# Moving the attention output mix of the second query half from the Vector engine to GpSimd, with a shifted schedule for the router work

A Trainium2 kernel in raw Bass, reviewed for correctness before it was run.

## The reference

~~~python
import numpy as np
import jax
import jax.numpy as jnp
def _softmax(x, axis=-1):
    return jax.nn.softmax(x, axis=axis)
def _gelu(x):
    return jax.nn.gelu(x, approximate=True)
def _silu(x):
    return jax.nn.silu(x)
def _sigmoid(x):
    return jax.nn.sigmoid(x)
def _layernorm(x, axis=-1, eps=1e-05):
    m = jnp.mean(x, axis=axis, keepdims=True)
    v = jnp.var(x, axis=axis, keepdims=True)
    return (x - m) / jnp.sqrt(v + eps)
def _scatter_add(tgt, idx, src, axis=0):
    return tgt.at[idx].add(src)
def _segment_sum(src, seg, n):
    return jax.ops.segment_sum(src, seg, n)
kernel_name = 'mk_seq_preln_d1_jaxref_r8_412ad1'
def setup_inputs(seed: int=0):
    np.random.seed(seed)
    _w = jnp.asarray
    def _L0_attn_setup():
        import jax, jax.numpy as jnp
        import numpy as np
        HIDDEN = 256
        N_HEADS = 16
        HEAD_DIM = HIDDEN // N_HEADS
        def rotate_half(x):
            x1, x2 = jnp.split(x, 2, axis=-1)
            return jnp.concatenate([-x2, x1], axis=-1)
        key = jax.random.key(seed)
        k0, k1, k2, k3, k4 = jax.random.split(key, 5)
        B, S = (1, 256)
        scale = 1.0 / np.sqrt(HIDDEN)
        return {'hidden_states': jax.random.normal(k0, (B, S, HIDDEN), dtype=jnp.float32), 'Wq': jax.random.normal(k1, (HIDDEN, HIDDEN), dtype=jnp.float32) * scale, 'Wk': jax.random.normal(k2, (HIDDEN, HIDDEN), dtype=jnp.float32) * scale, 'Wv': jax.random.normal(k3, (HIDDEN, HIDDEN), dtype=jnp.float32) * scale, 'Wo': jax.random.normal(k4, (HIDDEN, HIDDEN), dtype=jnp.float32) * scale, 'gate': jnp.zeros((1, N_HEADS, 1, 1), dtype=jnp.float32)}
    _L0_attn_in = _L0_attn_setup()
    def _L0_ffn_setup():
        import jax, jax.numpy as jnp
        import numpy as np
        B, S, H, F, E, K = (2, 128, 256, 688, 8, 2)
        key = jax.random.key(seed)
        k0, k1, k2, k3, k4 = jax.random.split(key, 5)
        x = jax.random.normal(k0, (B, S, H), dtype=jnp.float32)
        router_w = jax.random.normal(k1, (E, H), dtype=jnp.float32) * 0.02
        gate_w = jax.random.normal(k2, (E, F, H), dtype=jnp.float32) * 0.02
        up_w = jax.random.normal(k3, (E, F, H), dtype=jnp.float32) * 0.02
        down_w = jax.random.normal(k4, (E, H, F), dtype=jnp.float32) * 0.02
        return {'x': x, 'router_w': router_w, 'gate_w': gate_w, 'up_w': up_w, 'down_w': down_w}
    _L0_ffn_in = _L0_ffn_setup()
    _d = {'L0_attn_hidden_states': _L0_attn_in['hidden_states'], 'L0_attn_Wq': _L0_attn_in['Wq'], 'L0_attn_Wk': _L0_attn_in['Wk'], 'L0_attn_Wv': _L0_attn_in['Wv'], 'L0_attn_Wo': _L0_attn_in['Wo'], 'L0_attn_gate': _L0_attn_in['gate'], 'L0_ffn_router_w': _L0_ffn_in['router_w'], 'L0_ffn_gate_w': _L0_ffn_in['gate_w'], 'L0_ffn_up_w': _L0_ffn_in['up_w'], 'L0_ffn_down_w': _L0_ffn_in['down_w']}
    _x0 = _d['L0_attn_hidden_states']
    _d['L0_attn_hidden_states'] = jax.random.normal(jax.random.fold_in(jax.random.key(seed), 1), (1, 1024, 256), dtype=_x0.dtype)
    del _x0
    return _d
def reference(L0_attn_hidden_states, L0_attn_Wq, L0_attn_Wk, L0_attn_Wv, L0_attn_Wo, L0_attn_gate, L0_ffn_router_w, L0_ffn_gate_w, L0_ffn_up_w, L0_ffn_down_w):
    def _L0_attn_ref(hidden_states, Wq, Wk, Wv, Wo, gate):
        import jax, jax.numpy as jnp
        import numpy as np
        HIDDEN = 256
        N_HEADS = 16
        HEAD_DIM = HIDDEN // N_HEADS
        def rotate_half(x):
            x1, x2 = jnp.split(x, 2, axis=-1)
            return jnp.concatenate([-x2, x1], axis=-1)
        B, S, H = hidden_states.shape
        q = hidden_states @ Wq.T
        k = hidden_states @ Wk.T
        v = hidden_states @ Wv.T
        inv_freq = 1.0 / 10000.0 ** (jnp.arange(0, H, 2, dtype=jnp.float32) / H)
        t = jnp.arange(S, dtype=jnp.float32)
        freqs = t[:, None] * inv_freq[None, :]
        emb = jnp.concatenate([freqs, freqs], axis=-1)[None]
        cos, sin = (jnp.cos(emb), jnp.sin(emb))
        q = q * cos + rotate_half(q) * sin
        k = k * cos + rotate_half(k) * sin
        def split_heads(x):
            return x.reshape(B, S, N_HEADS, HEAD_DIM).transpose(0, 2, 1, 3)
        q, k, v = (split_heads(q), split_heads(k), split_heads(v))
        k_feat = jax.nn.elu(k) + 1.0
        memory = jnp.einsum('bhsd,bhse->bhde', k_feat, v)
        norm_term = k_feat.sum(axis=2)
        q_feat = jax.nn.elu(q) + 1.0
        mem_out = jnp.einsum('bhsd,bhde->bhse', q_feat, memory)
        denom = jnp.einsum('bhsd,bhd->bhs', q_feat, norm_term)[..., None]
        mem_out = mem_out / denom
        scale = 1.0 / jnp.sqrt(jnp.float32(HEAD_DIM))
        scores = jnp.einsum('bhqd,bhkd->bhqk', q, k) * scale
        attn = jnp.einsum('bhqk,bhkd->bhqd', jax.nn.softmax(scores, axis=-1), v)
        g = jax.nn.sigmoid(gate)
        combined = g * mem_out + (1.0 - g) * attn
        combined = combined.transpose(0, 2, 1, 3).reshape(B, S, H)
        return combined @ Wo.T
    def _L0_ffn_ref(x, router_w, gate_w, up_w, down_w):
        import jax, jax.numpy as jnp
        import numpy as np
        B, S, H, F, E, K = (2, 128, 256, 688, 8, 2)
        b, s, h = x.shape
        xf = x.reshape(-1, h)
        logits = xf @ router_w.T
        top_v, top_i = jax.lax.top_k(logits, K)
        probs = jax.nn.softmax(top_v.astype(jnp.float32), axis=-1).astype(logits.dtype)
        combine = jnp.sum(jax.nn.one_hot(top_i, E, dtype=x.dtype) * probs[..., None], axis=1)
        g = jnp.einsum('th,efh->etf', xf, gate_w)
        u = jnp.einsum('th,efh->etf', xf, up_w)
        y = jnp.einsum('etf,ehf->eth', jax.nn.silu(g) * u, down_w)
        out = jnp.einsum('te,eth->th', combine, y)
        return out.reshape(b, s, h)
    x = L0_attn_hidden_states
    x = x + _L0_attn_ref(_layernorm(x, axis=-1), L0_attn_Wq, L0_attn_Wk, L0_attn_Wv, L0_attn_Wo, L0_attn_gate)
    x = x + _L0_ffn_ref(_layernorm(x, axis=-1), L0_ffn_router_w, L0_ffn_gate_w, L0_ffn_up_w, L0_ffn_down_w)
    return x
_drawn_inputs = setup_inputs
def setup_inputs(seed=0):
    import zlib
    import numpy as np
    out = dict(_drawn_inputs(seed))
    spreads = {'L0_attn_gate': (0.0, 0.8)}
    factors = {'L0_ffn_router_w': 3.276,
     'L0_ffn_gate_w': 2.879,
     'L0_ffn_up_w': 2.855,
     'L0_ffn_down_w': 2.86}
    for name, (base, spread) in spreads.items():
        noise = np.random.default_rng([zlib.crc32(name.encode()), seed]).standard_normal(out[name].shape)
        drawn = base * np.exp(spread * noise) if base else spread * noise
        out[name] = jnp.asarray(drawn.astype(out[name].dtype))
    for name, factor in factors.items():
        out[name] = (out[name] * factor).astype(out[name].dtype)
    return out
~~~

## The kernel before

This version passed the check below.

Parts that the change does not touch are left out, as marked.

~~~python
import math
from contextlib import ExitStack
import concourse.bass as bass
from concourse import mybir
from concourse.alu_op_type import AluOpType as ALU
import numpy as np
ACT = mybir.ActivationFunctionType
F32, BF16, U32, I32 = mybir.dt.float32, mybir.dt.bfloat16, mybir.dt.uint32, mybir.dt.int32
AX = mybir.AxisListType
P = 128
T, H, NH = 1024, 256, 16
HD = H // NH
TT, HB = T // P, H // P
HALF = T // 2
E, F, K = 8, 688, 2
FB = [P, P, P, P, 112, 64]
FO = [sum(FB[:i]) for i in range(len(FB))]
FK = FB[:5] + [96]
UR = 32
PER = P // UR
CAP = 2 * P + UR
ENDS = 3
TILES = ([("A", e) for e in range(E - ENDS)]
         + [t for m in range(E // PER) for t in [("B", PER * m + j) for j in range(PER)] + [("M", m)]]
         + [("A", e) for e in range(E - ENDS, E)])
NT = len(TILES)
GATED = [t for t in range(NT) if TILES[t][0] != "M"]
ROWS_IN = sorted(range(NT), key=lambda t: t - PER - 0.5 if TILES[t][0] == "M" else t)
WIDE = P + UR
NHID = 5
DIRECT = NT - ENDS
NY = 4
MORE = (T - CAP + P - 1) // P
NMORE = 16
NSLOT = (E * T) + P
ROW = H + 3
EPS = 1e-5
NQ = NH // 4
UNITS = 2 * NQ
STEPS = 32
GROUPS = 6
QPART = [0, 0, 1, 1, 0, 2]
KPART = [0, 1, 0, 1, 2, 0]
SROWS = GROUPS * HD
LEAD = 44
FIRST = 38
PEEL = 13
WAKE = 24
MINUS_ONES = float(np.array(0xBF80BF80, np.uint32).view(np.float32))
C_ID, C_MASK, C_TRI, C_LTI, C_J, C_IOTA = 0, 128, 256, 384, 448, 456
C_COUNT = C_IOTA + E
C_PAD = C_COUNT + NMORE
C_TOK = C_PAD + 1
C_LIST = C_TOK + TT
NCONST = C_LIST + E
# ... lines 56 to 73 left out
def block_kernel(nc, x_d, w_d, rope_d, const_d, gate_d, router_d, gu_d, dn_d, out_d):
    ctx = ExitStack()
    with ctx:
        WORDS = 53200
        mem = ctx.enter_context(nc.sbuf_tensor("mem", [P, WORDS], F32))
        psum = ctx.enter_context(nc.psum_tensor("psum", [P, 8, 512], F32))
# ... lines 80 to 89 left out
        G = 0
# ... lines 91 to 111 left out
        A = E * HB * 2 * F
# ... lines 113 to 208 left out
        xg_d = nc.dram_tensor("xg_d", [NSLOT, ROW], F32).ap()
        sum_d = nc.dram_tensor("sum_d", [T + P, H], F32).ap()
        def sem(name):
            return ctx.enter_context(nc.semaphore(name))
# ... lines 213 to 254 left out
        QK_IDX = [(0, 0), (1, 0), (0, 1), (1, 1)]
        QK_BANK = [4, 6, 0, 4]
        ONES_V = NQ * T * 3 // 4
        LIN_TURN = [(0, 0), (1, 0), (0, 1), (1, 1)]
        TURN_BANK, STATE_BANK = [6, 7, 4, 5], 6
# ... lines 260 to 263 left out
        ALL = STEPS * UNITS
# ... lines 265 to 272 left out
        LW = P + 8
        LIN = [list(range(g, min(g + 3, HB * TT))) for g in range(0, HB * TT, 3)]
        LIN_BANK = [4, 5, 6, 7, 6, 7]
        LAST_QUERY, TURN_STEP, STATE_STEP = [1, 3], [5, 7, 9, 11], list(range(13, 29))
        LIN_STEP, LIN_LATE = [35, 35, 37, 37], {1: 4, 3: 5}
        def bank(hf, idx):
            return (4, 6, 5, 4, 6, 7, 6, 6)[idx] if hf else 7
        TAIL = ALL - LEAD + 4
        LAST = STEPS * (UNITS - 1)
        FIRST_X = ALL - 14
        TURN, RETURN = 9, 15
        RETURNS = {NQ: 29, NQ + 1: STEPS, NQ + 2: RETURN}
        def has_seven(n):
            u, r = n // STEPS, n % STEPS
            return n >= PEEL and (r >= RETURNS.get(u, RETURN) or r < TURN - 2 and u != NQ + 2)
        RING, at_step = [], {4: -1, 5: -2, 7: -3}
        for n in range(TAIL):
            RING.append(min((b for b in at_step if b < 7 or has_seven(n)), key=lambda b: at_step[b]))
            at_step[RING[n]] = n
        def score_bank(n, t):
            if isinstance(n, int):
                return n % 4 if n >= TAIL else RING[n]
            assert all(RING[k + t] == RING[t + 2 * STEPS] for k in range(0, NQ // 2 * 2 * STEPS, 2 * STEPS)), t
            return RING[t]
        def steps_back(n, t):
            at = n if isinstance(n, int) else t + 2 * STEPS
            d = next((d for d in range(1, at + 1) if RING[at - d] == RING[at]), None)
            return None if d is None or RING[at] == 7 and d > 5 else d
        def last_in_seven(n, t):
            at = n if isinstance(n, int) else t + 2 * STEPS
            return n - next(d for d in range(at) if at - d < TAIL and RING[at - d] == 7)
        POST = {NQ * STEPS + n: w for n, w in {
            15: (0, "combT", 0), 16: (0, "copy", 0), 17: (0, "combT", 1), 18: (0, "copy", 1),
            19: (0, "wo", 0), 22: (0, "wo", 1),
            STEPS + 12: (0, "xn2T", 2), STEPS + 13: (0, "copy", 2), STEPS + 14: (0, "xn2T", 3),
            STEPS + 15: (0, "copy", 3), STEPS + 17: (0, "logits", 0),
            STEPS + 27: (0, "rank", 0),
            3 * STEPS + 13: (1, "combT", 0), 3 * STEPS + 15: (1, "copy", 0),
            3 * STEPS + 19: (1, "wo", 0), 3 * STEPS + 23: (1, "wo", 1)}.items()}
        SIDE = {NQ * STEPS + n: w for n, w in {
            21: ("add", 0), 23: ("stats", 0), 25: ("add", 1), 27: ("stats", 1), 29: ("stats", 2), 31: ("stats", 3),
            33: ("spread", 0), 35: ("norm", 0), 37: ("norm", 1), 39: ("norm", 2), 41: ("norm", 3),
            43: ("norm", 4), 45: ("norm", 5), 47: ("norm", 6), 49: ("norm", 7),
            STEPS + 19: ("best", 0), STEPS + 21: ("index", 0), STEPS + 23: ("chosen", 0),
            STEPS + 25: ("weights", 0), STEPS + 29: ("slots", 0), STEPS + 31: ("slots", 1),
            STEPS + 33: ("base", 0)}.items()}
        def shares(qd):
            return omg.rearrange("p (q j) -> p q j", q=NQ)[:, qd].unsqueeze(1).to_broadcast([P, 4, 4])
        def mixed(qd):
            return comb.rearrange("p n (q c) -> p q n c", q=NQ)[:, qd]
        def linear(qd, hf):
            return lin[:, 4 * hf:4 * hf + 4].rearrange("p n (q c) -> p q n c", q=NQ)[:, qd]
        def shared(t):
            return TILES[t][0] == "M"
        def experts(t):
            kind, e = TILES[t]
            return range(PER * e, PER * e + PER) if kind == "M" else (e,)
        def loads(x):
            return sum(PER if shared(ROWS_IN[n]) else 1 for n in range(x % 2, x + 1, 2))
        def hidT(slot):
            return hidT_first[:, slot] if slot < 3 else hidT_more[:, slot - 3]
        LATE = E - ENDS - 1
        def downs(g):
            own = (LATE, GATED.index(DIRECT - 2))
            start = GATED[g - 1] if g - 1 not in own else GATED[g]
            return range(start, GATED[g] if g not in own else GATED[g + 1])
        LAST_B = GATED.index(DIRECT - 2)
        def downs_between(g):
            return downs(g) if GATED[g] > DIRECT else downs(g)[:1] if g == LAST_B else ()
        def wide(g):
            return WIDE if TILES[GATED[g]][0] == "B" else P
        def hidden_of(t):
            kind, e = TILES[t]
            if kind != "M":
                return [GATED.index(t)]
            return [GATED.index(TILES.index(("B", n))) for n in experts(t)]
        def last_use(g):
            return max(t for t in range(NT) if g in hidden_of(t))
        def rows_behind(g):
            at = lambda n: ROWS_IN.index(GATED[n])
            return range(at(g) + 1, at(g + 1) + 1)
        def adds(t):
# ... lines 355 to 373 left out
        def _(sp):
# ... lines 375 to 450 left out
            sp.dma_start(sum_d[T:], x[:, 0]).then_inc(sum_init, 16)
            sp.wait_ge(v_staged, UNITS)
            sp.wait_ge(scattered[0], 16 * K * 4)
            load_xg(0)
# ... lines 455 to 489 left out
        def _(pool):
# ... lines 491 to 495 left out
            def reciprocal_root(c, n):
                pool.wait_ge(var_ready, n)
                nc.gpsimd.tensor_tensor(rstd[:, c], rstd[:, c], half_c[:, c], ALU.pow).then_inc(rstd_ready, 1)
            for g in range(4):
                c = slice(2 * g, 2 * g + 2)
                reciprocal_root(c, g + 1)
                if g < 3:
                    pool.wait_ge(rstd_ready, g + 1)
                    nc.gpsimd.tensor_tensor(shift[:, c], less[:, c], rstd[:, c], ALU.mult).then_inc(shift_ready, 1)
            pool.memset(v[:, :, :, P:].rearrange("p n b c -> p (n b) c"), 1.0).then_inc(ones_set, 1)
            pool.memset(vst.rearrange("p a n j c -> p (a n j c)"), 1.0).then_inc(ones_set, 1)
            pool.wait_ge(ones_set, 4)
            def stage_v(u, sl, qd):
                c = qd % 2 * 4 * HD
                src = v[:, :, qd // 2, c:c + 4 * HD].rearrange("p n (j c) -> p n j c", c=HD)
                nc.gpsimd.tensor_copy(vst[:, sl, :, :, 0:HD], src).then_inc(v_staged, 1)
            def fill(lo, hi):
                pool.dma_start(xg_d[lo:hi].rearrange("(n p) h -> p n h", p=P),
                               xn2[:, 0, 0:1].to_broadcast([P, (hi - lo) // P, ROW])).then_inc(xg_filled, 16)
            def other(i):
                w, hf = QK_IDX[i]
                m = (tmp, tmp_odd)[i % 2]
                pool.wait_ge(rope_mul, i + 1)
                nc.gpsimd.tensor_tensor((kT, qT)[w][:, 1, cols(hf)], m[:, 2], m[:, 3], ALU.add).then_inc(rope_1, 1)
            def feature(to, e, hf, n):
                c = cols(hf)
                pool.wait_ge(nexp_ready, n)
                nc.gpsimd.tensor_tensor(to[:, :, c], to[:, :, c], e, ALU.add).then_inc(feat_ready, 1)
            def last_queries():
                pool.wait_ge(rope_0, 3)
                pool.wait_ge(q_copied, 2)
                for k in range(2):
                    nc.gpsimd.tensor_tensor(tmp[:, 2 * k:2 * k + 2], q_raw,
                                            rope[:, k, cols(1)].unsqueeze(1).to_broadcast([P, HB, HALF]),
                                            ALU.mult).then_inc(rope_3, 1)
                pool.wait_ge(rope_3, 2)
                nc.gpsimd.tensor_tensor(qT[:, 0, cols(1)], tmp[:, 0], tmp[:, 3], ALU.subtract).then_inc(rope_0, 1)
                nc.gpsimd.tensor_tensor(qT[:, 1, cols(1)], tmp[:, 1], tmp[:, 2], ALU.add).then_inc(rope_1, 1)
            def rest(i):
                w, hf = QK_IDX[i]
# ... lines 536 to 557 left out
            for i in range(3):
                w, hf = QK_IDX[i]
                pool.wait_ge(mid_ready[1], i + 1)
                nc.gpsimd.tensor_tensor(parts[:, w, 2, 1, cols(hf)], resid_1[:, i], parts[:, w, 1, 1, cols(hf)],
                                        ALU.subtract).then_inc(lo_ready[1], 1)
            pool.wait_ge(v_ready, 4)
# ... lines 564 to 566 left out
            pool.wait_ge(hi_ready[2], 1)
            nc.gpsimd.tensor_tensor(resid_3, qT[:, :, c], parts[:, 1, 0, :, c], ALU.subtract).then_inc(res_ready[2], 1)
            pool.wait_ge(mid_ready[2], 1)
            nc.gpsimd.tensor_tensor(parts[:, 1, 2, :, c], resid_3, parts[:, 1, 1, :, c],
                                    ALU.subtract).then_inc(lo_ready[2], 1)
            for i, (lo, hi) in enumerate(((0, 8), (8, 16))):
                pool.wait_ge(lin_inv, 1)
                src, g = lin_raw[:, lo:hi], slice(lo, hi)
                nc.gpsimd.tensor_tensor(lin_g[:, g].rearrange("p (n b) h -> p n (b h)", b=HB),
                                        lin_r[:, g].rearrange("p (n b) h -> p n (b h)", b=HB),
                                        gate.unsqueeze(1).to_broadcast([P, (hi - lo) // HB, NH]),
                                        ALU.mult).then_inc(pool_step, 1)
                pool.wait_ge(pool_step, i + 1)
                nc.gpsimd.tensor_tensor(lin.rearrange("p n (b h c) -> p (n b) h c", b=HB, c=HD)[:, g],
                                        src[:, :, 0:P].rearrange("p g (h c) -> p g h c", c=HD),
                                        lin_g[:, g].unsqueeze(3).to_broadcast([P, hi - lo, 8, HD]),
                                        ALU.mult).then_inc(lin_scaled, 1)
            pool.wait_ge(lin_ps, len(LIN))
            def load_gate_up(e):
                pool.wait_ge(mrow_in, 64 * (e + 2))
                if e == NQ:
                    pool.wait_ge(q_in, queries_in(UNITS))
                for to, src in gate_up_pieces(gu[:, e], gu_d[:, e]):
                    pool.dma_start(to, src).then_inc(gu_in, 16)
            def mix(u):
                pool.wait_ge(oT_read, 4 * u + 1)
                nc.gpsimd.tensor_tensor(den_g, den_r, shares(u), ALU.mult).then_inc(oT_read, 1)
                pool.wait_ge(lin_scaled, 2)
                pool.wait_ge(oT_read, 4 * u + 3)
                nc.gpsimd.tensor_tensor(mixed(u), mixed(u), linear(u, 0), ALU.add).then_inc(oT_read, 1)
            FILLS = [(0,), (1, 2), (3, 4), (5, 6, 7)]
            pool.wait_ge(xg_set, 1)
            for u in range(NQ):
                load_gate_up(u)
                for e in FILLS[u]:
                    fill(e * T, (e + 1) * T)
                if u == NQ - 1:
                    fill(E * T, NSLOT)
                pool.wait_ge(av_ps, 8 * u + 8)
                stage_v(u + 2, u % 2, (u + 2) % NQ)
                mix(u)
            load_gate_up(NQ)
            def scatter(hf):
                pool.wait_ge(slot_ready, hf + 1)
                for n in range(4):
                    for k in range(K):
                        pool.indirect_dma_start(
                            out=xg_d, out_offset=bass.IndirectOffsetOnAxis(ap=slot[:, hf, k, n:n + 1], axis=0),
                            in_=xn2[:, n, k], in_offset=None).then_inc(scattered[hf], 16)
            def second_exp(hf):
                pool.wait_ge(top_ready, hf + 1)
                nc.gpsimd.tensor_tensor(pw_e, e_base, pw_d, ALU.pow).then_inc(pexp_ready, 1)
            reciprocal_root(slice(0, 4), 5)
            for u in (UNITS - 2, UNITS - 1):
                pool.wait_ge(av_ps, 8 * (u - 1))
                stage_v(u, u % 2, u % NQ)
                if u == UNITS - 2:
                    second_exp(0)
                    load_gate_up(NQ + 1)
            pool.wait_ge(xg_filled, 16 * (E + 1))
            scatter(0)
            load_gate_up(NQ + 2)
            def load_down(chunks):
                for c in chunks:
                    pool.dma_start(dn[0:FB[c], c], dn_d[FO[c]:FO[c] + FB[c]]).then_inc(dn_in, 16)
            def add_rows(t, k, to, done):
                pool.indirect_dma_start(
                    out=to, out_offset=bass.IndirectOffsetOnAxis(ap=token_y[:, t, k:k + 1], axis=0),
                    in_=yt[:, t % NY if t < NT else NY], in_offset=None, compute_op=ALU.add).then_inc(done, 16)
            def add_y(t):
                if t:
                    pool.wait_ge(y_added, 16 * adds(t - 1))
                if t == DIRECT:
                    pool.wait_ge(out_done, 16)
                pool.wait_ge(y_ready, t + 1)
                for k in range(K if shared(t) else 1):
                    if k:
                        pool.wait_ge(y_added, 16 * adds(t) - 16)
                    add_rows(t, k, sum_d if t < DIRECT else out_v, y_added)
            pool.wait_ge(sct_ps, LAST)
            load_down((0, 1, 2, 4))
            pool.wait_ge(sct_ps, ALL)
            pool.memset(dn[FB[5]:FK[5], 5], 0.0).then_inc(dn_set, 1)
            pool.wait_ge(dn_set, 1)
            load_down((3, 5))
            reciprocal_root(slice(4, 8), 6)
            second_exp(1)
            pool.wait_ge(lg_ps, 2)
            scatter(1)
            for to, src in gate_up_pieces(gu[:, E - 1], gu_d[:, E - 1]):
                pool.dma_start(to, src).then_inc(gu_in, 16)
            pool.wait_ge(sum_init, 48)
            for t in range(NT):
                add_y(t)
            pool.wait_ge(more_ready, 2)
            some = pool.value_load(more_i[0:1, 0:1], min_val=0, max_val=1)
            more = pool.value_load(more_i[0:1, 1:2], min_val=0, max_val=NMORE)
            with pool.If(some):
                pool.wait_ge(y_added, 16 * adds(NT - 1))
                for t in range(DIRECT, NT):
                    if t > DIRECT:
                        pool.wait_ge(more_again, 16 * (t - DIRECT))
                    add_rows(t, 0, sum_d, more_again)
                with pool.Fori(0, NMORE) as i:
                    with pool.If_lt(pool.to_reg(i), more):
                        pool.wait_ge(more_yt, i + 1)
# ... lines 673 to 675 left out
        def _(act):
# ... lines 677 to 683 left out
            def turned_xn(hf):
                for b in range(HB):
                    act.wait_ge(xnT_ps, 2 * hf + b + 1)
                    nc.scalar.copy(xnT[:, b, cols(hf)], psum[:, 2 * hf + b]).then_inc(xnT_ready, 1)
            normalise(0)
            normalise(1)
            act.wait_ge(w_in[0], 16)
            nc.scalar.copy(w_turned[:, 0, 0].rearrange("p (q r j) -> p q j r", r=HD, j=4),
                           wqkv[:, 0, 0].rearrange("p (q j r) -> p q j r", j=4, r=HD)).then_inc(w_turned_ready[0], 1)
            turned_xn(0)
            normalise(2)
            act.wait_ge(w_in[1], 16)
            nc.scalar.copy(w_turned[:, 1].rearrange("p b (q r j) -> p (b q) j r", r=HD, j=4),
                           wqkv[:, 1].rearrange("p b (q j r) -> p (b q) j r", j=4, r=HD)).then_inc(w_turned_ready[1], 1)
            turned_xn(1)
            act.wait_ge(gate_in, 16)
            nc.scalar.activation(gate_e, gate, ACT.Exp, scale=-1.0).then_inc(gexp_ready, 1)
            def hi_part(i, b):
                w, hf = QK_IDX[i]
                return nc.scalar.copy(parts[:, w, 0, b, cols(hf)], (kT, qT)[w][:, b, cols(hf)])
            def mid_part(i, b, src):
                w, hf = QK_IDX[i]
# ... lines 706 to 761 left out
            for b in range(HB):
                nc.scalar.copy(q_raw[:, b], psum[:, QK_BANK[3] + b]).then_inc(q_copied, 1)
            for i in range(2):
                turned_features(i)
# ... lines 766 to 786 left out
            def turned_copy(hf, n):
                if n < 2:
                    act.wait_ge(combT_ps, 2 * hf + n + 1)
                    nc.scalar.copy(combT[:, n], psum[:, bank(hf, n)]).then_inc(combT_ready, 1)
                else:
                    act.wait_ge(xn2T_ps, 2 * hf + n - 1)
                    nc.scalar.copy(xn2T[:, n - 2], psum[:, bank(hf, n + 2)]).then_inc(xn2T_ready, 1)
            def osb_copy(u, par):
                act.wait_ge(av_ps, 8 * u + 8)
                act.wait_ge(lin_scaled, 2)
                nc.scalar.copy(osb[:, par], psum[:, 6]).then_inc(osb_ready, 1)
            def steps(i, t):
                u, r, n = place(i, t)
# ... lines 800 to 870 left out
        def _(dve):
            V = nc.vector
# ... lines 873 to 877 left out
            def spreads(lo, hi, first=False):
# ... lines 879 to 881 left out
                if first:
                    V.tensor_scalar(less[:, lo:hi], mv[:, lo:hi, 0], -1.0, None, ALU.mult)
                V.tensor_scalar(rstd[:, lo:hi], mv[:, lo:hi, 1], EPS, None, ALU.add).then_inc(var_ready, 1)
            V.memset(ones_b, 1.0).then_inc(awake, 1)
            V.memset(max_ones[:, 0:ONES_V], MINUS_ONES).then_inc(kst_set, 1)
# ... lines 887 to 896 left out
            for n in (6, 7):
                V.tensor_scalar(xn[:, n], x[:, n], mv[:, n, 0:1], rstd[:, n:n + 1],
                                ALU.subtract, ALU.mult).then_inc(xn_ready[1], 1)
            dve.wait_ge(const_in, 16)
            V.tensor_copy(tri_b, const[:, C_TRI:C_TRI + P])
# ... lines 902 to 979 left out
            def mask_state():
# ... lines 981 to 984 left out
                V.tensor_tensor(state[:, :, P:], src[:, :, P:], mask[:, 0:P:HD].unsqueeze(1).to_broadcast([P, HB, 8]),
                                ALU.mult).then_inc(st_ready, 1)
            for s in range(LEAD):
                score_side(0, s)
# ... lines 989 to 991 left out
            def mix_sums(u):
                dve.wait_ge(oT_ps, u + 1)
                V.reciprocal(den_r, out_bank[:, :, :, HD]).then_inc(oT_read, 1)
            def mix_outputs(u, qd):
                dve.wait_ge(oT_read, 4 * u + 2)
                V.tensor_tensor(mixed(qd).rearrange("p n (j c) -> p n j c", c=HD), out_bank[:, :, :, 0:HD],
                                den_g.unsqueeze(3).to_broadcast([P, 4, 4, HD]), ALU.mult).then_inc(oT_read, 1)
            def mix(u, qd, hf):
                mix_sums(u)
                dve.wait_ge(oT_read, 4 * u + 1)
                V.tensor_tensor(den_g, den_r, shares(qd), ALU.mult).then_inc(oT_read, 1)
                mix_outputs(u, qd)
                dve.wait_ge(oT_read, 4 * u + 3)
                dve.wait_ge(lin_scaled, 2)
                V.tensor_tensor(mixed(qd), mixed(qd), linear(qd, hf), ALU.add).then_inc(oT_read, 1)
            def add_x(hf, n):
                dve.wait_ge(wo_ps, 2 * hf + n + 1)
                c = slice(4 * hf + 2 * n, 4 * hf + 2 * n + 2)
                V.tensor_tensor(x[:, c], x[:, c], psum[:, bank(hf, 2 + n)].rearrange("p (n c) -> p n c", n=2),
                                ALU.add).then_inc(x2_ready, 1)
            def second_stats(hf, n, last=False):
                dve.wait_ge(x2_ready, 2 * hf + n // 2 + 1)
# ... lines 1014 to 1016 left out
            def second_norm(hf, k, n):
# ... lines 1018 to 1024 left out
                V.tensor_scalar(xn2[:, n, k, 0:H], x[:, m], mv[:, m, 0:1], rstd[:, m:m + 1],
                                ALU.subtract, ALU.mult).then_inc(xn2_ready, 1)
            def best(hf):
                dve.wait_ge(lg_ps, hf + 1)
                V.tensor_copy(lg, psum[:, bank(hf, 6), 0:4 * E].rearrange("p (n e) -> p n e", e=E)).then_inc(lg_read, 1)
# ... lines 1030 to 1038 left out
            def choose(hf):
# ... lines 1040 to 1043 left out
                link(ins)
                V.tensor_tensor(chosen[:, 4 * hf:4 * hf + 4], onehot[:, 0], onehot[:, 1], ALU.add).then_inc(chosen_ready, 1)
            def row_weights(hf):
                dve.wait_ge(pexp_ready, hf + 1)
                link(V.tensor_scalar(pw_s, pw_e, 1.0, None, ALU.add))
                link(V.reciprocal(xn2[:, :, 0, H], pw_s))
                V.tensor_tensor(xn2[:, :, 1, H], xn2[:, :, 0, H], pw_e, ALU.mult)
                for k in range(K):
                    V.tensor_copy(xn2[:, :, k, H + 1], const[:, C_TOK + 4 * hf:C_TOK + 4 * hf + 4])
                    V.memset(xn2[:, :, k, H + 2], float(k))
            def positions(hf):
                dve.wait_ge(rank_ps, hf + 1)
                V.tensor_copy(cnt, psum[:, bank(hf, 7), 4 * E:5 * E])
                first = base_1 if hf else const[:, C_LIST:C_LIST + E]
                link(V.tensor_tensor(pos, psum[:, bank(hf, 7), 0:4 * E].rearrange("p (n e) -> p n e", e=E),
                                     first.unsqueeze(1).to_broadcast([P, 4, E]), ALU.add))
                for k in range(K):
                    ins = V.tensor_tensor(sel[:, k], onehot[:, k], pos, ALU.mult)
                link(ins)
            def slots(hf):
                link(V.tensor_reduce(slot_f, sel, AX.X, ALU.add))
                V.tensor_copy(slot[:, hf], slot_f).then_inc(slot_ready, 1)
            def second_base():
                link(V.tensor_scalar(low, cnt, float(P), None, ALU.max))
                link(V.tensor_tensor(base_1, low, const[:, C_LIST:C_LIST + E], ALU.add))
            def steps(i, t):
                u, r, n = place(i, t)
                if not (isinstance(n, int) and n + LEAD >= ALL):
                    score_side(i, t + LEAD)
                if isinstance(n, int) and n == 6:
                    dve.wait_ge(lin_ready, len(LIN))
                    V.reciprocal(lin_r, lin_raw[:, :, P:]).then_inc(lin_inv, 1)
                if r in (TURN + 1, TURN + 3) and t > STEPS:
                    if isinstance(u, int) and u > NQ:
                        if r == TURN + 1:
                            mix(u - 1, (u + 3) % NQ, 1)
                    elif r == TURN + 1:
                        mix_sums(u - 1)
                    else:
                        mix_outputs(u - 1, (u + 3) % NQ)
                if isinstance(n, int) and n == FIRST_X + 1:
                    xgT_copy(0)
                    take_meta(0)
                if isinstance(n, int) and n in SIDE:
                    f, k = SIDE[n]
                    if f == "add":
                        add_x(0, k)
                    if f == "stats":
                        second_stats(0, k, last=k == 3)
                    if f == "spread":
                        spreads(0, 4)
                    if f == "norm":
                        second_norm(0, k // 4, k % 4)
                    if f == "best":
                        best(0)
                    if f == "index":
                        best_index()
                    if f == "chosen":
                        choose(0)
                    if f == "weights":
                        row_weights(0)
                    if f == "slots":
                        slots(0) if k else positions(0)
                    if f == "base":
                        second_base()
            def turned_x(par):
                return V.tensor_copy(xgT[:, par, :, 0:P], psum[:, 7, 0:HB * P].rearrange("p (b c) -> p b c", b=HB))
            def xgT_copy(x):
# ... lines 1112 to 1115 left out
                if kind == "M":
                    V.tensor_copy(xgT_m, psum[:, 6, 0:HB * P].rearrange("p (b c) -> p b c", b=HB)).then_inc(xgT_ready, 1)
                    return
                par = GATED.index(t) % 2
                if kind == "B":
                    j = e % PER
                    dve.wait_ge(xgT_ready, ROWS_IN.index(TILES.index(("M", e // PER))) + 1)
                    V.tensor_copy(xgT[:, par, :, P:], xgT_m[:, :, UR * j:UR * j + UR])
                turned_x(par).then_inc(xgT_ready, 1)
            def times(half, slot, n):
                m = 3 - half
                ins = V.tensor_tensor(hidT(slot)[:, 3 * half:3 * half + m, 0:n], act_g[:, half, 0:m, 0:n],
                                      psum[:, 2 * half + 1, 0:m * n].rearrange("p (c t) -> p c t", c=m), ALU.mult)
                if half:
                    ins = V.tensor_tensor(hidT(slot)[0:FB[5], 5, 0:n], act_end[0:FB[5], 0:n],
                                          psum[FB[5]:, 2, 2 * n:3 * n], ALU.mult)
                return ins
            def hidden_half(g, half):
# ... lines 1134 to 1231 left out
        def _(pe):
# ... lines 1233 to 1284 left out
            def lin_state(b, n):
                if n % 4 == 0:
                    pe.wait_ge(kft_ready, LIN_TURN.index((b, n // 4)) + 1)
                    pe.wait_ge(ones_set, 3)
                ins = mm(psum[:, STATE_BANK, b * LW:(b + 1) * LW], kfeat_tok[:, n, b * P:(b + 1) * P], v[:, n, b],
# ... lines 1290 to 1318 left out
            def score_t(i, t):
# ... lines 1320 to 1325 left out
                elif isinstance(n, int) and n >= TAIL:
                    pe.wait_ge(max_ready, STEPS // 2 * UNITS)
                elif steps_back(n, t):
                    pe.wait_ge(exp_ready, n - steps_back(n, t) + 1)
                elif score_bank(n, t) == 7:
                    if t < 2 * STEPS:
                        pe.wait_ge(lin_ready, len(LIN))
                    if not isinstance(u, int) or u:
                        pe.wait_ge(oT_read, 4 * u - (t > STEPS))
                    if isinstance(u, int) and u == NQ:
                        pe.wait_ge(x2_ready, 2)
# ... lines 1337 to 1349 left out
            def turn_o(u, par, scores=None):
                pe.wait_ge(osb_ready, u + 1)
                if isinstance(u, int) and u == UNITS - 1:
                    pe.wait_ge(xgT_ready, 1)
                if scores is not None:
                    pe.wait_ge(exp_ready, scores)
                if isinstance(u, int) and u == NQ:
                    pe.wait_ge(x2_ready, 2)
                if isinstance(u, int) and u == NQ + 1:
                    pe.wait_ge(slot_ready, 1)
                for b in range(4):
# ... lines 1361 to 1369 left out
            def post(hf, f, k):
                if f == "combT":
                    if hf:
                        pe.wait_ge(oT_read, 4 * (NQ + 2 * k + 2))
                        pe.wait_ge(exp_ready, TAIL)
                    else:
                        pe.wait_ge(oT_read, 4 * NQ)
                        if k:
                            pe.wait_ge(combT_ready, 1)
                    for n in range(4):
                        ins = nc.tensor.transpose(psum[:, bank(hf, k), n * P:(n + 1) * P],
                                                  comb[:, n, k * P:(k + 1) * P], ident)
                    ins.then_inc(combT_ps, 1)
                if f == "wo":
                    blocks = range(HB) if not hf else (0,)
                    pe.wait_ge(combT_ready, 2 * hf + len(blocks))
                    pe.wait_ge(wo_in, 16)
                    if k and not hf:
                        pe.wait_ge(x2_ready, 1)
                    ins = project(hf, k, blocks)
                    if not hf:
                        ins.then_inc(wo_ps, 1)
                if f == "xn2T":
                    b = k - 2
                    pe.wait_ge(xn2_ready, 8 * hf + 4)
                    if not hf:
                        pe.wait_ge(xn2T_ready, 1) if b else pe.wait_ge(oT_read, 4 * (NQ + 1))
                    for n in range(4):
                        ins = nc.tensor.transpose(psum[:, bank(hf, 4 + b), n * P:(n + 1) * P],
                                                  xn2[:, n, 0, b * P:(b + 1) * P], ident)
                    ins.then_inc(xn2T_ps, 1)
                if f == "logits":
                    pe.wait_ge(xn2T_ready, 2 * hf + 2)
                    pe.wait_ge(router_in, 16)
                    for n in range(4):
                        for b in range(HB):
                            ins = mm(psum[:, bank(hf, 6), n * E:(n + 1) * E], xn2T[:, b, n * P:(n + 1) * P],
                                     router[:, b], start=(b == 0), stop=(b == HB - 1))
                    ins.then_inc(lg_ps, 1)
                if f == "rank":
                    pe.wait_ge(chosen_ready, hf + 1)
                    o = psum[:, bank(hf, 7), 0:4 * E]
                    c = chosen[:, 4 * hf:4 * hf + 4].rearrange("p n e -> p (n e)")
                    mm(o, tri_b, c, start=True, stop=False)
                    for n in range(3):
                        ins = mm(o[:, (n + 1) * E:].rearrange("p (n e) -> p n e", e=E), ones_b,
                                 chosen[:, 4 * hf + n:4 * hf + n + 1].to_broadcast([P, 3 - n, E]), start=False,
                                 stop=(n == 2))
                    o = psum[:, bank(hf, 7), 4 * E:5 * E]
                    for n in range(4):
                        ins = mm(o, ones_b, chosen[:, 4 * hf + n], start=(n == 0), stop=(n == 3))
                    ins.then_inc(rank_ps, 1)
            def last_query(k):
# ... lines 1423 to 1433 left out
            for s in range(FIRST):
                score(0, s, again=s in (10, 11, 12))
                if s in LAST_QUERY:
                    last_query(2 + LAST_QUERY.index(s))
                if s in TURN_STEP:
                    lin_turn(*LIN_TURN[TURN_STEP.index(s)])
                if s in STATE_STEP:
                    lin_state(STATE_STEP.index(s) // TT, STATE_STEP.index(s) % TT)
                for j, at_score in enumerate(LIN_STEP):
                    if s == at_score:
                        lin_out(j)
            pe.wait_ge(lin_ready, 2)
            def steps(i, t):
                u, r, n = place(i, t)
                score_t(i, t)
                if isinstance(n, int) and n < 2 * (LEAD - FIRST) - 1:
                    for k in range(2 - n % 2):
                        score(i, FIRST + t + (t + 1) // 2 + k)
# ... lines 1452 to 1465 left out
                if isinstance(n, int) and n == FIRST_X:
                    pe.wait_ge(oT_read, 4 * (UNITS - 1))
                    turn_x(0)
            def columns(par, e, n, half, up):
# ... lines 1470 to 1477 left out
            def gate_up(g, half, ups=(0, 1)):
                e = TILES[GATED[g]][1]
                if half == 0 and 0 in ups:
                    pe.wait_ge(xgT_ready, ROWS_IN.index(GATED[g]) + 1)
                    pe.wait_ge(gu_in, 48 * needs(g))
                if g and 0 in ups:
# ... lines 1484 to 1492 left out
            def turn_x(x):
# ... lines 1494 to 1497 left out
                turned(x % 2, 6 if shared(ROWS_IN[x]) else 7).then_inc(xgT_ps, 1)
            def products(to, slots, es, r, second=0):
                for c, n in enumerate(FK):
                    if second and c == 3:
# ... lines 1502 to 1577 left out
def kernel(**inputs):
# ... lines 1579 to 1597 left out
    args = [nc.dram_tensor(n, a.shape, mybir.dt.from_np(a.dtype), kind="ExternalInput").ap()
            for n, a in arrays.items()]
    args.append(nc.dram_tensor("out", [1, T, H], F32, kind="ExternalOutput").ap())
# ... lines 1601 to 1603 left out
~~~

## The change

For units 4 to 6 the Vector engine ran the whole mix itself: reciprocal, gate share, scaling and addition of the linear branch. The change gives these units the split already used for units 0 to 3. The Vector engine keeps the two steps that read PSUM, and GpSimd does the share multiply and the final add in SBUF. The first half's transposes, logits, expert choice and slot steps move a few steps later to fit the new order, and the transpose that reuses bank 7 now waits only until the mix outputs have been read.

~~~diff
--- before.py
+++ after.py
@@ -303,20 +303,20 @@
             return n - next(d for d in range(at) if at - d < TAIL and RING[at - d] == 7)
         POST = {NQ * STEPS + n: w for n, w in {
             15: (0, "combT", 0), 16: (0, "copy", 0), 17: (0, "combT", 1), 18: (0, "copy", 1),
             19: (0, "wo", 0), 22: (0, "wo", 1),
-            STEPS + 12: (0, "xn2T", 2), STEPS + 13: (0, "copy", 2), STEPS + 14: (0, "xn2T", 3),
-            STEPS + 15: (0, "copy", 3), STEPS + 17: (0, "logits", 0),
-            STEPS + 27: (0, "rank", 0),
+            STEPS + 15: (0, "xn2T", 2), STEPS + 16: (0, "copy", 2), STEPS + 17: (0, "xn2T", 3),
+            STEPS + 18: (0, "copy", 3), STEPS + 20: (0, "logits", 0),
+            STEPS + 31: (0, "rank", 0),
             3 * STEPS + 13: (1, "combT", 0), 3 * STEPS + 15: (1, "copy", 0),
             3 * STEPS + 19: (1, "wo", 0), 3 * STEPS + 23: (1, "wo", 1)}.items()}
         SIDE = {NQ * STEPS + n: w for n, w in {
             21: ("add", 0), 23: ("stats", 0), 25: ("add", 1), 27: ("stats", 1), 29: ("stats", 2), 31: ("stats", 3),
             33: ("spread", 0), 35: ("norm", 0), 37: ("norm", 1), 39: ("norm", 2), 41: ("norm", 3),
             43: ("norm", 4), 45: ("norm", 5), 47: ("norm", 6), 49: ("norm", 7),
-            STEPS + 19: ("best", 0), STEPS + 21: ("index", 0), STEPS + 23: ("chosen", 0),
-            STEPS + 25: ("weights", 0), STEPS + 29: ("slots", 0), STEPS + 31: ("slots", 1),
-            STEPS + 33: ("base", 0)}.items()}
+            STEPS + 23: ("best", 0), STEPS + 25: ("index", 0), STEPS + 27: ("chosen", 0),
+            STEPS + 29: ("weights", 0), STEPS + 33: ("slots", 0), STEPS + 35: ("slots", 1),
+            STEPS + 37: ("base", 0)}.items()}
         def shares(qd):
             return omg.rearrange("p (q j) -> p q j", q=NQ)[:, qd].unsqueeze(1).to_broadcast([P, 4, 4])
         def mixed(qd):
             return comb.rearrange("p n (q c) -> p q n c", q=NQ)[:, qd]
@@ -589,12 +589,12 @@
                 for to, src in gate_up_pieces(gu[:, e], gu_d[:, e]):
                     pool.dma_start(to, src).then_inc(gu_in, 16)
             def mix(u):
                 pool.wait_ge(oT_read, 4 * u + 1)
-                nc.gpsimd.tensor_tensor(den_g, den_r, shares(u), ALU.mult).then_inc(oT_read, 1)
+                nc.gpsimd.tensor_tensor(den_g, den_r, shares(u % NQ), ALU.mult).then_inc(oT_read, 1)
                 pool.wait_ge(lin_scaled, 2)
                 pool.wait_ge(oT_read, 4 * u + 3)
-                nc.gpsimd.tensor_tensor(mixed(u), mixed(u), linear(u, 0), ALU.add).then_inc(oT_read, 1)
+                nc.gpsimd.tensor_tensor(mixed(u % NQ), mixed(u % NQ), linear(u % NQ, u // NQ), ALU.add).then_inc(oT_read, 1)
             FILLS = [(0,), (1, 2), (3, 4), (5, 6, 7)]
             pool.wait_ge(xg_set, 1)
             for u in range(NQ):
                 load_gate_up(u)
@@ -619,8 +619,9 @@
             reciprocal_root(slice(0, 4), 5)
             for u in (UNITS - 2, UNITS - 1):
                 pool.wait_ge(av_ps, 8 * (u - 1))
                 stage_v(u, u % 2, u % NQ)
+                mix(u - 2)
                 if u == UNITS - 2:
                     second_exp(0)
                     load_gate_up(NQ + 1)
             pool.wait_ge(xg_filled, 16 * (E + 1))
@@ -644,8 +645,9 @@
                         pool.wait_ge(y_added, 16 * adds(t) - 16)
                     add_rows(t, k, sum_d if t < DIRECT else out_v, y_added)
             pool.wait_ge(sct_ps, LAST)
             load_down((0, 1, 2, 4))
+            mix(UNITS - 2)
             pool.wait_ge(sct_ps, ALL)
             pool.memset(dn[FB[5]:FK[5], 5], 0.0).then_inc(dn_set, 1)
             pool.wait_ge(dn_set, 1)
             load_down((3, 5))
@@ -1073,12 +1075,9 @@
                 if isinstance(n, int) and n == 6:
                     dve.wait_ge(lin_ready, len(LIN))
                     V.reciprocal(lin_r, lin_raw[:, :, P:]).then_inc(lin_inv, 1)
                 if r in (TURN + 1, TURN + 3) and t > STEPS:
-                    if isinstance(u, int) and u > NQ:
-                        if r == TURN + 1:
-                            mix(u - 1, (u + 3) % NQ, 1)
-                    elif r == TURN + 1:
+                    if r == TURN + 1:
                         mix_sums(u - 1)
                     else:
                         mix_outputs(u - 1, (u + 3) % NQ)
                 if isinstance(n, int) and n == FIRST_X + 1:
@@ -1392,9 +1391,9 @@
                 if f == "xn2T":
                     b = k - 2
                     pe.wait_ge(xn2_ready, 8 * hf + 4)
                     if not hf:
-                        pe.wait_ge(xn2T_ready, 1) if b else pe.wait_ge(oT_read, 4 * (NQ + 1))
+                        pe.wait_ge(xn2T_ready, 1) if b else pe.wait_ge(oT_read, 4 * (NQ + 1) - 1)
                     for n in range(4):
                         ins = nc.tensor.transpose(psum[:, bank(hf, 4 + b), n * P:(n + 1) * P],
                                                   xn2[:, n, 0, b * P:(b + 1) * P], ident)
                     ins.then_inc(xn2T_ps, 1)
~~~

## The check

The check is the build for the chip, then a run in the instruction-level simulator with its race detector on. The run must end, and the outputs must be finite and agree with the reference within bounds. The ways it can end:

A. it passes
B. a data race: two accesses to the same memory (SBUF, PSUM or DRAM) that nothing orders, a PSUM bank conflict among them
C. a semaphore race: a wait that different increments can meet, or an increment or clear that is not ordered with a wait and can change what the wait sees
D. deadlock or hang: instructions wait on each other for ever, whether the build finds the cycle, the simulator stops, or the run times out
E. NaN or inf turns up in an output or on the way
F. wrong values: finite, but they differ from the reference by more than the check allows
G. a read of memory that was never written or still holds another tile's data, or an access out of bounds
H. the build refuses the kernel: no space, an operand or instruction that the hardware rules do not allow, or a check of the builder such as low-precision accumulation
I. the chip stops the program with an error

## The review, before the run

`oT_read` carries the new order, with four increments per unit. They are `mix_sums` (4u+1, Vector), `den_g` (4u+2), `mix_outputs` (4u+3, Vector) and the linear add (4u+4). For units 4 to 6 the second and fourth now come from GpSimd. Unit 7 stays wholly on Vector.

**Checked and found safe**
- Indices: `shares(u % NQ)`, `mixed(u % NQ)` and `linear(u % NQ, u // NQ)` give quads 0 to 2 of half 1. Vector's `(u + 3) % NQ` names the same quad.
- Engine rules: GpSimd touches only `den_r`, `den_g`, `omg`, `comb` and `lin`, all in SBUF. Vector still does the reads of `out_bank`.
- `den_r`: `mix_sums(u+1)` overwrites it only after Vector's own `mix_outputs(u)` waited for 4u+2, which means GpSimd has read it.
- `den_g`: GpSimd rewrites it after its previous `mix` waited for 4u+3. Unit 7's Vector write waits for 29, which needs every earlier increment.
- GpSimd waits 4u+1 and 4u+3 and the Vector wait 4u+2 each need all earlier increments, so they are exact.
- `xn2T` now waits for 19, which is `mix_outputs(4)`. Bank 7 has been read by then, and add(4) cannot come first.
- Score reuse of bank 7 in unit 6 waits for 4·6−1 = 23, which needs `mix_outputs(5)`.
- Router shift: rank runs at unit 5 step 31, positions at unit 6 step 1, slots at step 3. `has_seven` keeps scores out of bank 7 there until step 15, and `turn_o(5)` waits for `slot_ready`.
- Deadlock: `second_exp(0)` follows mix(4), which needs Vector steps 10 and 12 of unit 5. Vector needs `pexp_ready` only at step 29. `stage_v(7)` precedes mix(5). mix(6) needs `sct_ps` 224, while PE first waits for 28 at step 242. No cycle is visible.
- The wait for 28 at `FIRST_X` is exact. `mix_sums(7)` follows `turn_o(7)`, which PE issues later.

**The doubtful place**
The second half's first `combT` keeps `pe.wait_ge(oT_read, 4 * (NQ + 2 * k + 2))`, which is 24 for k = 0. It transposes `comb[:, n, 0:P]`, quads 0 and 1, so it needs add(4) and add(5).

Before the change all of units 4 to 6 ran in Vector order, so 24 could only mean add(5). Now add(5) belongs to GpSimd, while `mix_sums(6)` is issued by Vector at unit 7 step 10. The `combT` sits at unit 7 step 13.

Count without add(5): 20 for units 0 to 4, then `mix_sums(5)`, `den_g(5)` and `mix_outputs(5)` make 23, and `mix_sums(6)` makes 24. The wait can pass while GpSimd's add on quad 1 is outstanding.

No shown line orders add(5) before `mix_sums(6)`.
- `mix_sums(6)` waits only for `oT_ps` 7. `turn_o(6)` shows waits for `osb_ready` and exponentials.
- `stage_v(7)` is ahead of mix(5) on GpSimd, so `v_staged` does not cover the add.
- The scatter after mix(5) reaches PE no earlier than `turn_x(0)` at step 242, after this `combT`.
- `den_g(6)` would prove add(5), but it gives count 26, and PE waits for 24.
- `exp_ready` 216 concerns only the scores.

The first half's wait for 16 lacked this weakness. There `mix_sums(4)` needs `turn_o(4)`, which PE issues after that wait.

In time, add(5) should land about a unit earlier, so the simulated values should be right. An order-aware detector should object to the wait, or failing that to the `comb` read against GpSimd's write. Hidden PE lines could hold an ordering wait, which is the main reason to doubt a failure.

The least trusted place is the wait for 24 in the second half's `combT`.

Chances: A 27%, B 8%, C 57%, D 4%, E 0.5%, F 1.5%, G 1%, H 0.5%, I 0.5%.

Forecast: C

## The result

The version failed with a semaphore race.

~~~text
SemaphoreRace: PE (I-4700) waits for semaphore $176 oT_read >= 24, which can be met by Pool (I-504) (incremented it to 24) and also by Pool (I-504) (incremented it to 24), DVE (I-2214) (incremented it to 25), Pool (I-541) (incremented it to 26), DVE (I-2216) (incremented it to 27): on hardware the wait may pass after either.
~~~

## The repair

A later version passed the same check. Against the failing version:

~~~diff
--- before.py
+++ after.py
@@ -987,18 +987,20 @@
                 V.tensor_tensor(state[:, :, P:], src[:, :, P:], mask[:, 0:P:HD].unsqueeze(1).to_broadcast([P, HB, 8]),
                                 ALU.mult).then_inc(st_ready, 1)
             for s in range(LEAD):
                 score_side(0, s)
                 if s == STEPS - 1:
                     mask_state()
             out_bank = psum[:, 7].rearrange("p (b j c) -> p b j c", b=4, j=4)
             def mix_sums(u):
                 dve.wait_ge(oT_ps, u + 1)
+                if isinstance(u, int) and u:
+                    dve.wait_ge(oT_read, 4 * u)
                 V.reciprocal(den_r, out_bank[:, :, :, HD]).then_inc(oT_read, 1)
             def mix_outputs(u, qd):
                 dve.wait_ge(oT_read, 4 * u + 2)
                 V.tensor_tensor(mixed(qd).rearrange("p n (j c) -> p n j c", c=HD), out_bank[:, :, :, 0:HD],
                                 den_g.unsqueeze(3).to_broadcast([P, 4, 4, HD]), ALU.mult).then_inc(oT_read, 1)
             def mix(u, qd, hf):
                 mix_sums(u)
                 dve.wait_ge(oT_read, 4 * u + 1)
                 V.tensor_tensor(den_g, den_r, shares(qd), ALU.mult).then_inc(oT_read, 1)
~~~

## Why

**The fault.** `oT_read` gets four increments per unit. They are `mix_sums` (4u+1), the `den_g` product (4u+2), `mix_outputs` (4u+3) and the linear add (4u+4).

The change moves the second and fourth of units 4 to 6 from the Vector engine to GpSimd, through `mix(u - 2)` and `mix(UNITS - 2)`. Among the waits it leaves alone is that of the second half's `combT`:

`pe.wait_ge(oT_read, 4 * (NQ + 2 * k + 2))`

For k = 0 this waits for 4·(4+2) = 24. The transpose then reads `comb[:, n, 0:P]`, which is quads 0 and 1. Unit 5's last step, now on GpSimd, is the add into quad 1.

**The arithmetic.** Without that add, units 0 to 4 give 20. Unit 5's `mix_sums`, `den_g` and `mix_outputs` bring the count to 23. The next increment is meant to be the add of unit 5.

But `mix_sums(6)` on the Vector engine waits only for `dve.wait_ge(oT_ps, u + 1)`. It sits at step 10 of unit 7, ahead of the `combT` at step 13, so it too can supply the 24th increment. Before the change the Vector engine issued unit 5's add itself, ahead of `mix_sums(6)`, so 24 meant only that add.

**The message.** The counts match this reading.
- Pool (I-504), to 24, is unit 5's add.
- DVE (I-2214), to 25, is `mix_sums(6)`.
- Pool (I-541), to 26, is `den_g` of unit 6.
- DVE (I-2216), to 27, is `mix_outputs(6)`.

In the run the add came first. The tool still objects because the wait can be met by more than one set of increments. Among the lines shown, only this `combT` wait on PE comes to 24 at that place.

**The repair.** The added lines in `mix_sums` do the work:

`if isinstance(u, int) and u:`
`dve.wait_ge(oT_read, 4 * u)`

For u = 6 the Vector engine holds `mix_sums(6)` until the count is 24. Without the add the count stops at 23, so 24 now proves the add, and 25 can only follow it. The PE wait keeps its number and regains its meaning. This is a real ordering of the add before the transpose, so it cures the fault and does not merely silence the check.

The same line also acts on the other whole-number units above 0. The failure shown needs it only for u = 6. Units whose number is not a Python integer get no wait.

**What is not to blame.** The repair keeps the moved GpSimd calls, the `u % NQ` and `u // NQ` indices, the shifted `POST` and `SIDE` entries, and the `xn2T` wait of 19. The later version passes with all of them. The wait of 19 has no such weakness, because the add that makes 20 itself waits for 19 and `mix_sums(5)` follows `mix_outputs(4)` on the Vector engine.

**Not settled.** Both lists in the message contain the add, so that 24 can be reached without it is read from the code. The tool's rule for ending its second list at 27 is not shown. Nor is it shown whether values would have been right, since the run stopped at the race. A narrower repair, with the wait only for u = 6, is not run.

## On a chip

It could do harm on a chip: if GpSimd were late with unit 5's add, PE could pass at 24 and transpose quad 1 of `comb` without its linear branch, giving finite wrong values. This rests on the code and on the Trainium skill's page "Trainium Architecture — The Big Picture", which says that the engines run in parallel and synchronize only through semaphores. In the simulated run the add came first, so harm needs GpSimd to slip behind `mix_sums(6)`; how likely that is on a chip is not run.

## The review in hindsight

The review was right in both letter and place. The deciding step was to count without the suspect increment: "`mix_sums(5)`, `den_g(5)` and `mix_outputs(5)` make 23, and `mix_sums(6)` makes 24." It then looked for anything that orders the add before `mix_sums(6)` and found only `oT_ps`.

The contrast with the first half also held up. There the wait for 16 precedes PE's own `turn_o(4)`, so `mix_sums(4)` cannot supply the count. That kept the review from condemning every wait on `oT_read`.

Its remark that `den_g(6)` gives 26 matches the tool's I-541 line. Its list of safe items agrees with the repair, which touches none of them except by the added wait in `mix_sums`, and that version passes. No real flaw shows.

## What to carry to other kernels

When work moves from one engine to another but keeps incrementing the same semaphore, recount every wait on that semaphore, including waits on third engines that the change does not touch. For each wait, leave out the increment it is meant to prove and see whether a later increment from another engine can fill the number. If it can, one mend is to make that later increment wait for the earlier count first, as the repair does with `dve.wait_ge(oT_read, 4 * u)`; recount the new wait in the same way and check that it closes no cycle.
